# A change to a kernel

A Trainium2 kernel in raw Bass. Each change is traced through the code before it is run; then its result is given, and at the end why.

## The kernel

This version passes the check below. Parts that the changes do not touch are left out, as marked.

~~~python
from contextlib import ExitStack
import concourse.bass as bass
from concourse import mybir
from concourse.alu_op_type import AluOpType as ALU
ACT = mybir.ActivationFunctionType
AX = mybir.AxisListType
F32 = mybir.dt.float32
BF16 = mybir.dt.bfloat16
F16 = mybir.dt.float16
U8 = mybir.dt.uint8
U16 = mybir.dt.uint16
P = 128
B = 8
D = 256
DC = D // P
T = B * P
EPS = 1e-5
NEG = -1.0e30
FAR = -3.0e38
HF = 512
NH = T // HF
CH, CI = 16, 8
# ... lines 23 to 25 left out
NB0 = -(-F0 // P)
LAST0 = F0 - (NB0 - 1) * P
GROUP = 32
E1, I1, NG1, TKG, K1 = 32, 128, 8, 3, 4
CAP = -(-5 * T // (4 * E1))
SLOTS = E1 * CAP
SC = SLOTS // P
# ... lines 33 to 39 stand in the diff
    with ctx:
        def sb(name, shape, dt=F32):
            return ctx.enter_context(nc.sbuf_tensor(name, shape, dt))
        sems = {}
        def S(name):
            if name not in sems:
                sems[name] = ctx.enter_context(nc.semaphore(name))
            return sems[name]
        X = sb("X", [P, B, D])
        xn = sb("xn", [P, B, D])
# ... lines 50 to 56 stand in the diff
        identh = sb("identh", [P, P], F16)
        causal = sb("causal", [P, P], BF16)
        chgroup = sb("chgroup", [P, P])
        before = sb("before", [P, P], BF16)
        onesb = sb("onesb", [P, P], BF16)
        slot_iota = sb("slot_iota", [P, CAP])
        bbc = sb("bbc", [P, 5, D])
        small = sb("small", [P, NSMALL])
        skip = small[:, 0:1]
        bcol = small[:, 1:13].rearrange("p (a w) -> p a w", a=3)
        bias0 = small[:, 13:29]
        ebias = small[:, 29:61]
# ... lines 69 to 74 stand in the diff
        veps = sb("veps", [P, B])
# ... lines 76 to 82 stand in the diff
        W1 = R1[:, 0:DC * F0].rearrange("p (c f) -> p c f", c=DC)
# ... lines 84 to 104 stand in the diff
        ub = R2[:, 6144:8192].rearrange("p (b d) -> p b d", b=B)
        wb = R2[:, 12288:14336].rearrange("p (b d) -> p b d", b=B)
        hid = R2[:, 0:1024].rearrange("p (n t) -> p n t", n=2)
        hg = R2[:, 1024:2048].rearrange("p (n t) -> p n t", n=2)
# ... lines 109 to 112 left out
        sel = wr0[:, 0:F0 // 2].bitcast(BF16)
# ... lines 114 to 146 left out
        VP = sb("VP", [P, 4096])
        VS = VP[:, :].rearrange("p (b h e) -> p b h e", b=B, h=16)
# ... lines 149 to 170 left out
        EW16 = [two_experts(t_) for t_ in (
# ... lines 172 to 175 left out
            wr0,
            PT[:, :, :].rearrange("p a k -> p (a k)"))]
        PS = ctx.enter_context(nc.psum_tensor("PS", [P, 8, 512], F32))
# ... lines 179 to 202 stand in the diff
                return [(4 * (4 * gh + j) + 2 * rp + k, 32 * (2 * rp + k), 24, 4 * gh + j)
                        for k in range(2) for j in range(4)]
            return [(8 * (u % 2) + 2 * j + k, 64 * k, 48, 4 * (u % 2) + j) for k in range(2) for j in range(4)]
        def mask_of(c, b):
            return xmask[:, b, :] if c is CROSS else causal[:, :]
        def kv_head(c, h):
            return h // 4 if c["n"] == "ax" else h
# ... lines 210 to 252 stand in the diff
            load(b2cat[:, :], A["b2"], "b_e0")
            load(m8[:, :], A["masks"], "b_ax")
# ... lines 255 to 270 stand in the diff
            sp.wait_ge(S("stored"), 16 * B)
        @block.gpsimd
        def _(pool):
            chain = [0]
            def link(ins):
                chain[0] += 1
                ins.then_inc(S("pool_chain"), 1)
                pool.wait_ge(S("pool_chain"), chain[0])
# ... lines 279 to 297 left out
                g.tensor_tensor(X[:, b, :], X[:, b, :], bbc[:, c["ob"], :], ALU.add).then_inc(S("x_biased"), 1)
            def spreads(c, stage, then=None):
                upb = c["upb"]
                U = upb * B
# ... lines 302 to 311 left out
                            g.tensor_tensor(c["LM"][:, t % 3, 4 * k:4 * k + 4, :],
                                            mx[:, t % 4, 4 * k:4 * k + 4].unsqueeze(2).broadcast_to([P, 4, P]),
                                            mask_of(c, t // upb).unsqueeze(1).broadcast_to([P, 4, P]),
                                            ALU.subtract).then_inc(S("att_lm"), 1)
# ... lines 316 to 327 left out
            g.tensor_scalar(negidb[:, :], ident[:, :], -1.0, None, ALU.mult).then_inc(S("const"), 1)
# ... lines 329 to 331 left out
            g.tensor_copy(identh[:, :], ident[:, :]).then_inc(S("const"), 1)
            band(chgroup, chgroup[:, :].rearrange("p (a i) -> p a i", a=CH), 0, CI - 1,
                 [[-CI, CH], [0, CI]]).then_inc(S("const"), 1)
            link(g.memset(onesb[:, :], 1.0))
            g.affine_select(out=before[:, :], in_=onesb[:, :], compare_op=ALU.is_ge, fill=0.0, base=-1,
                            pattern=[[1, P]], channel_multiplier=-1).then_inc(S("const"), 1)
            g.iota(slot_iota[:, :], pattern=[[1, CAP]], base=-1000, channel_multiplier=0,
                   allow_small_or_imprecise_dtypes=True).then_inc(S("const"), 1)
            for b in range(B):
# ... lines 341 to 347 stand in the diff
                for m in range(DC):
                    v = xnT[:, m, :].rearrange("p (b c) -> p b c", b=B)[:, :, h * CI:(h + 1) * CI]
                    k = ctxT[:, m, :].rearrange("p (b c) -> p b c", b=B)[:, :, h * CI:(h + 1) * CI]
                    g.tensor_tensor(kv[:, h % 2, m, :].rearrange("p (b i j) -> p b i j", b=B, i=CI),
                                    v.unsqueeze(3).broadcast_to([P, B, CI, CI]),
                                    k.unsqueeze(2).broadcast_to([P, B, CI, CI]),
                                    ALU.mult).then_inc(S("kv_ready"), 1)
# ... lines 355 to 364 left out
            for half in range(NH):
                pool.wait_ge(S("xn16_hi"), half + 1)
                ts = slice(half * HF, (half + 1) * HF)
# ... lines 368 to 389 left out
            for j in range(NH * DC):
                half, ic = divmod(j, DC)
# ... lines 392 to 400 left out
        def _(act):
            s = nc.scalar
            chain = [0]
            def link(ins):
                chain[0] += 1
                ins.then_inc(S("act_chain"), 1)
                act.wait_ge(S("act_chain"), chain[0])
            def xnt(stage, b):
# ... lines 409 to 444 stand in the diff
                        if u >= 2:
                            act.wait_ge(S("att_t1"), past(c, "t1") + u - 1)
                        w = P if cross else 2 * P
                        s.activation(nT[:, u % 2, 0:w], bank(5, w), ACT.Copy).then_inc(S("att_nT"), 1)
                    u = t - 9
                    if 0 <= u < U and u % upb == upb - 1:
                        b = u // upb
                        act.wait_ge(S("att_t2"), past(c, "t2") + b + 1)
                        if b >= 2:
                            act.wait_ge(S("att_proj"), past(c, "proj") + b - 1)
                        s.activation(attT[:, b % 2, :, :], bank(6, 256).rearrange("p (c t) -> p c t", c=DC),
                                     ACT.Copy).then_inc(S("att_attT"), 1)
# ... lines 457 to 462 stand in the diff
                        if u >= 4:
                            act.wait_ge(S("att_pv"), past(c, "pv") + u - 3)
                        for k in range(2):
                            s.activation(PTm[:, u % 4, 4 * k:4 * k + 4, :],
                                         bank(2 + (2 * u + k) % 3).rearrange("p (h q) -> p h q", h=4),
                                         ACT.Exp, scale=c["sc"]).then_inc(S("att_exp"), 1)
# ... lines 469 to 474 stand in the diff
            for half in range(NH):
                act.wait_ge(S("xnT_ready"), 2 * B + (half + 1) * B // NH)
                ts = slice(half * HF, (half + 1) * HF)
                s.activation(xn16[:, 0, :, ts], xnT[:, :, ts], ACT.Copy).then_inc(S("xn16_hi"), 1)
# ... lines 479 to 494 left out
            for i in range(NH * NB0):
# ... lines 496 to 499 left out
                act.wait_ge(S("up0_ps"), i + 1)
                if i >= 2:
# ... lines 502 to 507 stand in the diff
            s.activation(rs1, bank(2, B * E1).rearrange("p (b e) -> p b e", b=B), ACT.Sigmoid).then_inc(S("score1"), 1)
            for b in range(B):
# ... lines 510 to 550 left out
        def _(dve):
            v = nc.vector
            chain = [0]
            def link(ins):
                chain[0] += 1
                ins.then_inc(S("dve_chain"), 1)
                dve.wait_ge(S("dve_chain"), chain[0])
            def variance(b):
                link(v.bn_stats(stats[:, b, :], X[:, b, :]))
                v.bn_aggr(mv[:, b, :], stats[:, b, :]).then_inc(S("var_ready"), 1)
            def add_to_x(b, src):
                x = X[:, b, :]
                v.tensor_tensor(x, x, src, ALU.add).then_inc(S("x_updated"), 1)
            def update(b, stage, src):
                add_to_x(b, src)
                if stage < 5:
                    dve.wait_ge(S("x_updated"), stage * B + b + 1)
                    variance(b)
            def normalise(stage, b):
# ... lines 570 to 621 stand in the diff
                        dve.wait_ge(S("att_t1"), past(c, "t1") + u + 1)
                        r = rec[:, u % 2, :]
                        if cross:
# ... lines 625 to 627 left out
                            to = att[:, b % 2, gh * P:(gh + 1) * P].rearrange("p (j r k d) -> p j r k d", j=4, r=2, k=2)[:, :, rp]
                        else:
                            o = bank(7, 2 * P).rearrange("p (k j e) -> p j k e", j=4, k=2)
                            r = r.rearrange("p (j k) -> p j k", j=4)
                            to = att[:, b % 2, u % 2 * P:(u % 2 + 1) * P].rearrange("p (j k d) -> p j k d", j=4, k=2)
# ... lines 633 to 644 left out
                    if t < U:
                        dve.wait_ge(S("att_s"), past(c, "s") + t + 1)
                        if t >= 4:
                            dve.wait_ge(S("att_lm"), past(c, "lm") + 2 * (t - 3))
# ... lines 649 to 651 left out
                    if done:
                        dve.wait_ge(S("x_updated"), stage * B + b + 1)
                        variance(b)
# ... lines 655 to 662 stand in the diff
                                       ALU.mult).then_inc(S("ub"), 1)
            for b in range(B):
                dve.wait_ge(S("skip_ps"), b + 1)
                v.tensor_tensor(wb[:, b, :], CT[:, b, :], bank(4 + b % 2, 256), ALU.mult).then_inc(S("wb_ready"), 1)
# ... lines 667 to 710 left out
            for i in range(NH * NB0):
# ... lines 712 to 725 left out
                if i % NB0 == NB0 - 1:
                    half = i // NB0
                    dve.wait_ge(S("down0"), i + 1)
                    for t in range(4):
                        b = 4 * half + t
                        dve.wait_ge(S("x_flat"), b + 1)
# ... lines 732 to 737 stand in the diff
            link(v.memset(mk1[:, :, E1:36], NEG))
            dve.wait_ge(S("score1"), 1)
            link(v.tensor_tensor(sb1, rs1, ebias[:, :].unsqueeze(1).broadcast_to([P, B, E1]), ALU.add))
# ... lines 741 to 839 left out
        def _(pe):
            PRODUCTS = ((0, 0), (0, 1), (1, 0))
            def mm(o_, l, r, start, stop):
                return nc.tensor.matmul(o_, l, r, start=start, stop=stop)
# ... lines 844 to 846 left out
            def keep_busy(n):
                w = ident[:, :].bitcast(BF16)
                for _ in range(n):
                    mm(bank(7, 256), w[:, 0:P], w, True, True)
            def xnt(stage, b):
                i = stage * B + b
                pe.wait_ge(S("ln_done"), i + 1)
                if b >= 2:
                    pe.wait_ge(S("xnT_ready"), i - 1)
# ... lines 856 to 891 stand in the diff
                            pe.wait_ge(S("att_mx"), past(c, "mx") + 2 * u + k - 1)
                        mm(bank(k), identb[:, :], m_.unsqueeze(1).broadcast_to([P, 4, P]), True, False)
                def scores(u):
                    ts = slice(u // upb * P, (u // upb + 1) * P)
                    for j in range(4):
                        for k in range(2):
                            _, row, rows, idx = unit_heads(c, u)[4 * k + j]
# ... lines 899 to 910 left out
                def scores_by_key(u):
                    ts = slice(u // upb * P, (u // upb + 1) * P)
                    for j in range(4):
                        for k in range(2):
                            _, row, rows, idx = unit_heads(c, u)[4 * k + j]
                            ins = mm(PS[:, 2 + (2 * u + k) % 3, j * P:(j + 1) * P], c["KS"][row:row + rows, idx, ts],
                                     QS[row:row + rows, idx, ts], False, j == 3)
                    ins.then_inc(S("att_st"), 1)
                def pv(u):
                    b = u // upb
                    pe.wait_ge(S("att_exp"), past(c, "exp") + 2 * u + 2)
                    for k in range(2):
# ... lines 923 to 943 stand in the diff
                    if 0 <= t - 2 < U:
                        less_max(t - 2)
                        scores_by_key(t - 2)
                    if 5 <= t < U + 5:
                        pe.wait_ge(S("att_nT"), past(c, "nT") + t - 4)
                    if turned_x:
                        pe.wait_ge(S("xnT_ready"), (stage + 1) * B + turned_x)
# ... lines 951 to 974 left out
                    if 0 <= u < U and u % upb == upb - 1:
                        b = u // upb
                        pe.wait_ge(S("att_attT"), past(c, "attT") + min((t - 7) // upb, B))
                        if projected:
                            pe.wait_ge(S("x_updated"), stage * B + projected)
                        for cc in range(DC):
# ... lines 981 to 990 stand in the diff
                if b >= 2:
                    pe.wait_ge(S("wb_ready"), b - 1)
                mm(bank(4 + b % 2, 256), chgroup[:, :], ub[:, b, :], True, True).then_inc(S("skip_ps"), 1)
            pe.wait_ge(S("toe_loaded"), 16)
# ... lines 995 to 1030 left out
            def up(i):
                half, blk = divmod(i, NB0)
                m = P if blk < NB0 - 1 else LAST0
                ts = slice(half * HF, (half + 1) * HF)
# ... lines 1035 to 1045 left out
            def down(i):
                half, blk = divmod(i, NB0)
# ... lines 1048 to 1061 left out
            up(0)
            up(1)
            for i in range(n0):
# ... lines 1065 to 1070 stand in the diff
            for b in range(B):
                for dc in range(DC):
                    ins = mm(PS[:, 2, b * E1:(b + 1) * E1], xnT[:, dc, b * P:(b + 1) * P], rwT[:, dc, :], dc == 0, dc == 1)
            ins.then_inc(S("score1_ps"), 1)
            WT = WTs[1]
            pe.wait_ge(S("w_s1"), 16)
            for j in range(NH * DC):
                half, ic = divmod(j, DC)
                ts = slice(half * HF, (half + 1) * HF)
# ... lines 1080 to 1176 left out
def lay_out(a):
    import numpy as np
    def wt(*ws):
# ... lines 1180 to 1183 left out
    def by_rows(w):
        return w.T.reshape(DC, P, -1).transpose(1, 0, 2)
    def attn(n):
        return wt(a[f"{n}_Wq"], a[f"{n}_Wk"], a[f"{n}_Wv"], a[f"{n}_Wo"])
    small = np.zeros((P, NSMALL), np.float32)
# ... lines 1189 to 1194 left out
    small[:, 29:61] = a["L1_ffn_e_bias"]
    small[:, 61:93] = by_rows(a["L0_ffn_centroids"]).reshape(P, DC * NR)
    small[:, 93:157] = by_rows(a["L1_ffn_router_w"]).reshape(P, DC * E1)
# ... lines 1198 to 1203 stand in the diff
    rows[:, 2] = a["L1_attn_bo"]
    rows[:, 3, 0:64] = a["L1_xattn_bv"]
    rows[:, 4] = a["L1_xattn_bo"]
    toe = np.zeros((P, CH, D), np.float32)
# ... lines 1208 to 1214 left out
    sel = np.zeros((3, GROUP, F0), np.uint16)
# ... lines 1216 to 1219 left out
    return dict(
        x=a["x"].transpose(1, 0, 2), ctx=a["ctx_2048"].transpose(1, 0, 2),
        ctxT=a["ctx_2048"].reshape(T, DC, P).transpose(2, 1, 0),
# ... lines 1223 to 1226 left out
        small=small, rows=rows, toe=toe, sel=sel.reshape(3 * GROUP, F0),
# ... lines 1228 to 1230 left out
        experts=np.concatenate([gate, up, a["L1_ffn_W_down"].transpose(1, 0, 2)], axis=2))
# ... lines 1232 to 1246 left out
~~~

## The check

Each version is built for the chip and then run in the instruction-level simulator with its race detector on. The run must end, and the outputs must be finite and agree with the reference within bounds. A version can fail by a data race, a semaphore race, a deadlock, NaN or inf, wrong values, a read of memory that it has not written, or a refusal by the build. The simulator fills memory that was never written with NaN and refuses most reads of bytes that still belong to an earlier tile.

## Change 1, to the kernel above

~~~diff
--- before.py
+++ after.py
@@ -33,7 +33,7 @@
 SCALE1 = 2.5
 ESPAN = [(0, 11), (11, 22), (22, 32)]
 WRING = 16
-NSMALL = 157 + NB0
+NSMALL = 157 + NB0 + 2 * DC * 64
 NMASK = B * P + P
 def decoder_kernel(nc, A, out):
     ctx = ExitStack()
@@ -50,7 +50,8 @@
         xnT = sb("xnT", [P, DC, T])
         CT = sb("CT", [P, B, D])
         ctxT = sb("ctxT", [P, DC, T])
-        wr0 = sb("wr0", [P, 2048])
+        wr0 = sb("wr0", [P, 2064])
+        VX = sb("VX", [P, B, 64])
         WTs = [sb(f"WT{i}", [P, 4, DC, D]) for i in range(2)]
         ident = sb("ident", [P, P])
         identb = sb("identb", [P, P], BF16)
@@ -69,6 +70,7 @@
         cenT = small[:, 61:93].rearrange("p (c e) -> p c e", c=DC)
         rwT = small[:, 93:157].rearrange("p (c e) -> p c e", c=DC)
         b1col = small[:, 157:157 + NB0]
+        wkv = small[:, 157 + NB0:].rearrange("p (w c e) -> p w c e", w=2, c=DC)
         stats = sb("stats", [P, B, 6])
         mv = sb("mv", [P, B, 2])
         rstd = sb("rstd", [P, B])
@@ -76,7 +78,6 @@
         mhalf = sb("mhalf", [P, 1])
         mx = sb("mx", [P, 4, 8], BF16)
         rec = sb("rec", [P, 2, 8])
-        nT = sb("nT", [P, 2, 2 * P])
         negidb = sb("negidb", [P, P], BF16)
         b2cat = sb("b2cat", [NE0, D])
         R1 = sb("R1", [P, DC * F0 + NB0 * D])
@@ -84,21 +85,28 @@
         W2 = R1[:, DC * F0:DC * F0 + NB0 * D].rearrange("p (k d) -> p k d", k=NB0)
         EW = R1[:, 0:WRING * 3 * D].rearrange("p (e w) -> p e w", e=WRING)
         R2 = sb("R2", [P, 16384])
-        pair = R2[:, 0:4096].bitcast(F16).rearrange("p (s c t) -> p s c t", s=4, c=DC)
+        def four_parts(t):
+            return t.bitcast(F16).rearrange("p (s c t) -> p s c t", s=4, c=DC)
+        pair0 = four_parts(R1[:, 8192:12288])
+        pair1 = four_parts(R2[:, 0:4096])
         PTm = R2[:, 0:4096].rearrange("p (n h q) -> p n h q", n=4, h=8)
         QS = R2[:, 4096:8192].bitcast(F16).rearrange("p (g t) -> p g t", g=8)
         KSa = R1[:, 4096:8192].bitcast(F16).rearrange("p (g t) -> p g t", g=8)
         KSb = R2[:, 8192:12288].bitcast(F16).rearrange("p (g t) -> p g t", g=8)
-        VC = R2[:, 12288:12288 + B * 272].rearrange("p (b w) -> p b w", b=B)
+        KSx = R1[:, 8192:12288].bitcast(F16).rearrange("p (g t) -> p g t", g=8)
+        kx = R1[0:64, 0:1024].bitcast(F16).rearrange("p (s t) -> p s t", s=2)
+        qx = CT[:, :, :].rearrange("p b d -> p (b d)").bitcast(F16).rearrange("p (s c t) -> p s c t", s=2, c=DC)
+        VCz = wr0[:, 0:2064]
+        VC = VCz[:, 16:2064].rearrange("p (b h e) -> p b h e", b=B, h=8)
         Toe = R2[:, 8192:12288].rearrange("p (h l) -> p h l", h=CH)
         xmask = R2[:, 14464:14464 + B * P // 2].bitcast(BF16).rearrange("p (b k) -> p b k", b=B)
         att = R2[:, 14976:14976 + 2 * D].rearrange("p (n d) -> p n d", n=2)
         attT = R2[:, 15488:15488 + 2 * D].rearrange("p (n c t) -> p n c t", n=2, c=DC)
         m8 = R2[:, 16000:16000 + NMASK // 4].bitcast(U8)
+        nT = R2[:, 13824:14336].rearrange("p (n q) -> p n q", n=2)
         mk8 = m8[:, 0:B * P].rearrange("p (b k) -> p b k", b=B)
         mq8 = m8[:, B * P:B * P + P]
         LMs = R2[:, 12288:13824].bitcast(BF16).rearrange("p (n h k) -> p n h k", n=3, h=8)
-        LMx = wr0[:, 0:1536].bitcast(BF16).rearrange("p (n h k) -> p n h k", n=3, h=8)
         kv = R2[:, 0:2048].rearrange("p (n c t) -> p n c t", n=2, c=DC)
         zb = R2[:, 2048:4096].rearrange("p (n t) -> p n t", n=4)
         oT = R2[:, 4096:6144].rearrange("p (c t) -> p c t", c=DC)
@@ -179,24 +187,18 @@
         def bank(i, n=512, parts=P):
             return PS[0:parts, i, 0:n]
         qk_scr = [nc.dram_tensor(f"qk_scr{i}", (4, D, T), F16, kind="Internal").ap() for i in range(3)]
-        SELF0 = dict(n="a0", LM=LMs, H=16, dv=16, upb=2, wt=0, sc=0.25, qb=0, vb=None, ob=0, KS=KSa)
-        SELF1 = dict(n="a1", LM=LMs, H=16, dv=16, upb=2, wt=1, sc=0.25, qb=1, vb=1, ob=2, KS=KSb)
-        CROSS = dict(n="ax", LM=LMx, H=32, dv=8, upb=4, wt=0, sc=float(8.0 ** -0.5), qb=2, vb=3, ob=4, KS=KSb)
+        SELF0 = dict(n="a0", pair=pair0, LM=LMs, H=16, dv=16, upb=2, wt=0, sc=0.25, qb=0, vb=None, ob=0, KS=KSa)
+        SELF1 = dict(n="a1", pair=pair1, LM=LMs, H=16, dv=16, upb=2, wt=1, sc=0.25, qb=1, vb=1, ob=2, KS=KSb)
+        CROSS = dict(n="ax", LM=LMs, H=32, dv=8, upb=4, wt=0, sc=float(8.0 ** -0.5), qb=2, vb=3, ob=4, KS=KSx)
         ATTENTIONS = [SELF0, SELF1, CROSS]
         def past(c, event):
             total = 0
             for a in ATTENTIONS[:ATTENTIONS.index(c)]:
                 units = a["upb"] * B
-                total += {"qk_ps": jobs(a), "qk_hi": jobs(a), "qk": jobs(a),
-                          "stacked": 16 * 12 * (2 if a is CROSS else 1), "parked": 16 * 4,
+                total += {"qk_ps": 2 * 4, "qk_hi": 2 * 4, "qk": 2 * 4, "stacked": 16 * 12, "parked": 16 * 4,
                           "s": units, "st": units, "pv": units, "nT": units, "t1": units, "att": units,
                           "lm": 2 * units, "mx": 2 * units, "exp": 2 * units}.get(event, B)
             return total
-        def jobs(c):
-            return NH * (3 if c is CROSS else 4)
-        def job_list(c):
-            one = [(0, 0), (0, 1), (1, 0)] + ([] if c is CROSS else [(1, 1)])
-            return [(half, w, cc) for half in range(NH) for w, cc in one]
         def unit_heads(c, u):
             if c is CROSS:
                 gh, rp = divmod(u % 4, 2)
@@ -210,43 +212,52 @@
         def turned(stage, b):
             if stage in (1, 4, 5):
                 return PS[:, 5, 256:512]
-            return bank({0: 0, 2: 4, 3: 0}[stage] + b % 2, 256)
+            return bank((2 if stage == 3 and b < 4 else {0: 6, 2: 4, 3: 6}[stage]) + b % 2, 256)
         GE = 4
         NGR = E1 // GE
         GS = GE * CAP
         block = ctx.enter_context(nc.Block())
         @block.sync
         def _(sp):
-            tot = {}
             def load(dst, src, sem, **kw):
-                tot[sem] = tot.get(sem, 0) + 16
                 sp.dma_start(dst, src, **kw).then_inc(S(sem), 16)
             for b in range(B):
                 load(X[:, b, :], A["x"][:, b, :], f"x_loaded{b}")
-            load(Toe[:, :, :], A["toe"], "toe_loaded")
-            load(CT[:, :, :], A["ctx"], "ctx_loaded")
-            load(ctxT[:, :, :], A["ctxT"], "ctx_loaded")
-            load(sel[0:96, :].bitcast(U16), A["sel"], "sel_ready")
-            load(WTs[1][:, :, :, :], A["wt_a1"], "w_a1")
-            def stack(c):
-                scr = qk_scr[ATTENTIONS.index(c)]
+            load(ctxT[:, :, :], A["ctxT"], "ctxT_loaded")
+            def stack_rows(scr, to, parts, c, half, sem):
                 dv = c["dv"]
                 tiles = 4 if c is CROSS else 2
                 pitch = P // tiles
+                ts = slice(half * HF, (half + 1) * HF)
+                for tile in range(tiles):
+                    for term, part in enumerate(parts):
+                        row = pitch * tile + dv * term
+                        if to is KSx:
+                            src = scr[part, 0:64, ts].rearrange("(g d) t -> d g t", g=8)
+                        else:
+                            src = scr[part, :, ts].rearrange("(g s d) t -> s d g t", g=8, s=tiles)[tile]
+                        sp.dma_start(to[row:row + dv, :, ts], src).then_inc(S(sem), 16)
+            def stack(c):
+                scr = qk_scr[ATTENTIONS.index(c)]
                 for half in range(NH):
                     ts = slice(half * HF, (half + 1) * HF)
+                    sp.wait_ge(S("att_qk_hi"), past(c, "qk_hi") + 4 * (half + 1))
+                    sp.wait_ge(S("att_qk"), past(c, "qk") + 4 * (half + 1))
+                    for part in range(4):
+                        sp.dma_start(scr[part, :, ts].rearrange("(c p) t -> p c t", p=P),
+                                     c["pair"][:, part, :, ts]).then_inc(S(f"att_parked{half}"), 16)
                     sp.wait_ge(S(f"att_parked{half}"), past(c, "parked") + 64)
-                    for tile in range(tiles):
-                        for w, parts in ((0, (0, 0, 1)), (1, (2, 3, 2))):
-                            for term, part in enumerate(parts):
-                                row = pitch * tile + dv * term
-                                if w == 1 and c is CROSS:
-                                    src = scr[part, 0:64, ts].rearrange("(g d) t -> d g t", g=8)
-                                else:
-                                    src = scr[part, :, ts].rearrange("(g s d) t -> s d g t", g=8, s=tiles)[tile]
-                                dst = (QS, c["KS"])[w]
-                                sp.dma_start(dst[row:row + dv, :, ts], src).then_inc(S(f"att_stacked{half}"), 16)
+                    stack_rows(scr, QS, (0, 0, 1), c, half, f"att_stacked{half}")
+                    stack_rows(scr, c["KS"], (2, 3, 2), c, half, f"att_stacked{half}")
             stack(SELF0)
+            load(Toe[:, :, :], A["toe"], "toe_loaded")
+            load(CT[:, :, :], A["ctx"], "ctx_loaded")
+            load(sel[0:96, :].bitcast(U16), A["sel"], "sel_ready")
+            load(WTs[1][:, :, :, :], A["wt_a1"], "w_a1")
+            sp.wait_ge(S("kx_lo"), NH)
+            for part in range(2):
+                sp.dma_start(qk_scr[2][2 + part, 0:64, :], kx[:, part, :]).then_inc(S("kx_parked"), 16)
+            sp.wait_ge(S("kx_parked"), 32)
             sp.wait_ge(S("att_st"), 2 * B)
             load(W1[:, :, :], A["w1"], "w_e0")
             load(W2[:, :, :], A["w2"], "w_e0")
@@ -255,16 +266,33 @@
             sp.wait_ge(S("att_proj"), B)
             load(WTs[0][:, :, :, :], A["wt_ax"], "w_ax")
             stack(SELF1)
+            sp.wait_ge(S("w16_hi"), 2 * NH * NB0)
+            sp.wait_ge(S("w16_lo"), 2 * NH * NB0)
+            for half in range(NH):
+                stack_rows(qk_scr[2], KSx, (2, 3, 2), CROSS, half, f"kx_stacked{half}")
+            def expert(e):
+                sl = e % WRING
+                load(EW[:, sl, :], A["experts"][:, e, :], f"ew{sl // GE}")
+            for e in range(10):
+                expert(e)
+            for half in range(NH):
+                ts = slice(half * HF, (half + 1) * HF)
+                sp.wait_ge(S("qx_hi"), 2 * (half + 1))
+                sp.wait_ge(S("qx_lo"), 2 * (half + 1))
+                for part in range(2):
+                    sp.dma_start(qk_scr[2][part, :, ts].rearrange("(c p) t -> p c t", p=P),
+                                 qx[:, part, :, ts]).then_inc(S(f"qx_parked{half}"), 16)
+                sp.wait_ge(S(f"qx_parked{half}"), 32)
+                sp.wait_ge(S("att_st"), past(CROSS, "st") - B * (1 - half))
+                stack_rows(qk_scr[2], QS, (0, 0, 1), CROSS, half, f"qx_stacked{half}")
             sp.wait_ge(S("att_proj"), 2 * B)
             load(WTs[1][:, :, :, :], A["wt_s1"], "w_s1")
-            for e in range(E1):
-                if e == WRING:
-                    stack(CROSS)
+            sp.wait_ge(S("att_st"), past(CROSS, "st") + 4 * B)
+            for e in range(10, E1):
                 if e >= WRING and e % GE == 0:
                     sp.wait_ge(S("cwA_lo"), (e - WRING) // GE + 1)
                     sp.wait_ge(S("cwB_lo"), (e - WRING) // GE + 1)
-                sl = e % WRING
-                load(EW[:, sl, :], A["experts"][:, e, :], f"ew{sl // GE}")
+                expert(e)
             for b in range(B):
                 sp.wait_ge(S("x_updated"), 5 * B + b + 1)
                 sp.dma_start(out[:, b, :], X[:, b, :]).then_inc(S("stored"), 16)
@@ -341,7 +369,7 @@
                 add_row(SELF0, 0, b)
             spreads(SELF0, 0)
             pool.wait_ge(S("xnT_ready"), 2 * B)
-            pool.wait_ge(S("ctx_loaded"), 32)
+            pool.wait_ge(S("ctxT_loaded"), 16)
             for h in range(CH):
                 if h >= 2:
                     pool.wait_ge(S("conv_done"), 2 * (h - 1))
@@ -409,36 +437,36 @@
                 act.wait_ge(S("xnT_ps"), stage * B + b + 1)
                 s.activation(xnT[:, :, b * P:(b + 1) * P], turned(stage, b).rearrange("p (c t) -> p c t", c=DC),
                              ACT.Copy).then_inc(S("xnT_ready"), 1)
-            def park(c, half):
-                scr = qk_scr[ATTENTIONS.index(c)]
-                ts = slice(half * HF, (half + 1) * HF)
-                act.wait_ge(S("att_qk_hi"), past(c, "qk_hi") + (half + 1) * jobs(c) // NH)
-                act.wait_ge(S("att_qk"), past(c, "qk") + (half + 1) * jobs(c) // NH)
-                for part in range(4):
-                    if c is CROSS and part >= 2:
-                        act.dma_start(scr[part, 0:64, ts], pair[0:64, part, 0, ts]).then_inc(S(f"att_parked{half}"), 16)
-                    else:
-                        act.dma_start(scr[part, :, ts].rearrange("(c p) t -> p c t", p=P),
-                                      pair[:, part, :, ts]).then_inc(S(f"att_parked{half}"), 16)
+            def prepare(c, stage):
+                act.wait_ge(S("small"), 16)
+                i = 0
+                for half in range(NH):
+                    for b in range(4 * half, 4 * half + 4):
+                        xnt(stage, b)
+                    for w in range(2):
+                        for cc in range(DC):
+                            i += 1
+                            act.wait_ge(S("att_qk_ps"), past(c, "qk_ps") + i)
+                            s.activation(c["pair"][:, 2 * w, cc, half * HF:(half + 1) * HF], bank(2 * w + cc), ACT.Identity,
+                                         bias=bcol[:, c["qb"], 2 * w + cc:2 * w + cc + 1]).then_inc(S("att_qk_hi"), 1)
+            def cross_keys():
+                for half in range(NH):
+                    act.wait_ge(S("kx_ps"), half + 1)
+                    s.activation(kx[:, 0, half * HF:(half + 1) * HF], bank(half, parts=64), ACT.Identity,
+                                 bias=bcol[0:64, 2, 2:3]).then_inc(S("kx_hi"), 1)
+            def cross_queries(half):
+                for cc in range(DC):
+                    act.wait_ge(S("qx_ps"), DC * half + cc + 1)
+                    s.activation(qx[:, 0, cc, half * HF:(half + 1) * HF], bank(2 * half + cc), ACT.Identity,
+                                 bias=bcol[:, 2, cc:cc + 1]).then_inc(S("qx_hi"), 1)
             def attention(c, stage):
                 n, H, dv, upb = c["n"], c["H"], c["dv"], c["upb"]
                 cross = n == "ax"
-                if not cross:
-                    for b in range(B):
-                        xnt(stage, b)
-                act.wait_ge(S("small"), 16)
-                for i, (half, w, cc) in enumerate(job_list(c)):
-                    m = 64 if cross and w else P
-                    act.wait_ge(S("att_qk_ps"), past(c, "qk_ps") + i + 1)
-                    s.activation(pair[0:m, 2 * w, cc, half * HF:(half + 1) * HF], bank(i % 4, parts=m), ACT.Identity,
-                                 bias=bcol[0:m, c["qb"], 2 * w + cc:2 * w + cc + 1]).then_inc(S("att_qk_hi"), 1)
-                    if i == jobs(c) // NH:
-                        park(c, 0)
-                park(c, 1)
                 U = upb * B
-                for half in range(NH):
-                    act.wait_ge(S(f"att_parked{half}"), past(c, "parked") + 64)
-                for t in range(U + 16):
+                if c is SELF1:
+                    act.wait_ge(S("att_parked0"), past(c, "parked") + 64)
+                    act.wait_ge(S("att_parked1"), past(c, "parked") + 64)
+                for t in range(U + 17):
                     u = t - 5
                     if 0 <= u < U:
                         act.wait_ge(S("att_pv"), past(c, "pv") + u + 1)
@@ -457,6 +485,8 @@
                     u = t - 15
                     if 0 <= u < U and u % upb == upb - 1:
                         xnt(stage + 1, u // upb)
+                    if c is SELF1 and t in (U // 2 + 16, U + 16):
+                        cross_queries((t - 16) // U)
                     u = t - 2
                     if 0 <= u < U:
                         act.wait_ge(S("att_st"), past(c, "st") + u + 1)
@@ -469,6 +499,8 @@
             act.dma_start(WTs[0][:, :, :, :], A["wt_a0"]).then_inc(S("w_a0"), 16)
             act.dma_start(small[:, :], A["small"]).then_inc(S("small"), 16)
             act.dma_start(bbc[:, :, :], A["rows"]).then_inc(S("rows"), 16)
+            prepare(SELF0, 0)
+            cross_keys()
             attention(SELF0, 0)
             for b in range(B):
                 xnt(2, b)
@@ -502,6 +534,7 @@
                     act.wait_ge(S("hg"), i - 1)
                 s.activation(hid[0:m, i % 2, :], bank(i % 2, parts=m), ACT.Relu,
                              bias=b1col[0:m, blk:blk + 1]).then_inc(S("hid"), 1)
+            prepare(SELF1, 3)
             attention(SELF1, 3)
             attention(CROSS, 4)
             act.wait_ge(S("score1_ps"), 1)
@@ -570,52 +603,74 @@
                 dve.wait_ge(S("rstd"), stage * B + b + 1)
                 v.tensor_scalar(xn[:, b, :], X[:, b, :], mv[:, b, 0:1], rstd[:, b:b + 1], ALU.subtract,
                                 ALU.mult).then_inc(S("ln_done"), 1)
-            for b in range(B):
+            for b in range(6):
                 dve.wait_ge(S(f"x_loaded{b}"), 16)
                 variance(b)
-            for b in range(B):
+            for b in range(4):
                 normalise(0, b)
+            for b in range(6, B):
+                dve.wait_ge(S(f"x_loaded{b}"), 16)
+                variance(b)
+            for b in range(4, B):
+                normalise(0, b)
+            def prepare(c):
+                dv = c["dv"]
+                if c is SELF0:
+                    v.memset(VS[:, :, :, dv:2 * dv], 1.0)
+                dve.wait_ge(S("rows"), 16)
+                dve.wait_ge(S("small"), 16)
+                i = 0
+                for half in range(NH):
+                    ts = slice(half * HF, (half + 1) * HF)
+                    for w in range(2):
+                        for cc in range(DC):
+                            i += 1
+                            dve.wait_ge(S("att_qk_hi"), past(c, "qk_hi") + i)
+                            v.scalar_tensor_tensor(c["pair"][:, 2 * w + 1, cc, ts], bank(2 * w + cc),
+                                                   bcol[:, c["qb"], 2 * w + cc:2 * w + cc + 1],
+                                                   c["pair"][:, 2 * w, cc, ts], ALU.add, ALU.subtract).then_inc(S("att_qk"), 1)
+                    for b in range(4 * half, 4 * half + 4):
+                        dve.wait_ge(S("att_v_ps"), past(c, "v_ps") + b + 1)
+                        to = VS[:, b, :, 0:dv]
+                        of = bank(4 + b % 2, D).rearrange("p (h e) -> p h e", h=16)
+                        if c["vb"] is None:
+                            v.tensor_copy(to, of).then_inc(S("att_v"), 1)
+                        else:
+                            v.tensor_tensor(to, of, bbc[:, c["vb"], :].rearrange("p (h e) -> p h e", h=16),
+                                            ALU.add).then_inc(S("att_v"), 1)
+            def cross_keys():
+                for half in range(NH):
+                    ts = slice(half * HF, (half + 1) * HF)
+                    dve.wait_ge(S("kx_hi"), half + 1)
+                    v.scalar_tensor_tensor(kx[:, 1, ts], bank(half, parts=64), bcol[0:64, 2, 2:3], kx[:, 0, ts],
+                                           ALU.add, ALU.subtract).then_inc(S("kx_lo"), 1)
+                dve.wait_ge(S("vx_ps"), 1)
+                v.tensor_tensor(VX[:, :, :], bank(2).rearrange("p (b e) -> p b e", b=B),
+                                bbc[:, 3, 0:64].unsqueeze(1).broadcast_to([P, B, 64]), ALU.add).then_inc(S("vx"), 1)
+            def cross_values():
+                link(v.memset(VCz, 0.0))
+                v.memset(VC[:, :, :, 8:16], 1.0).then_inc(S("vc"), 1)
+                dve.wait_ge(S("vx"), 1)
+                v.tensor_copy(VC[:, :, :, 0:8], VX[:, :, :].rearrange("p b (h e) -> p b h e", h=8)).then_inc(S("vc"), 1)
+                dve.wait_ge(S("b_ax"), 16)
+                link(v.tensor_tensor(xmask[:, :, :], mk8[:, :, :],
+                                     mq8[:, :].unsqueeze(1).broadcast_to([P, B, P]), ALU.max))
+                v.tensor_scalar(xmask[:, :, :], xmask[:, :, :], NEG, None, ALU.mult).then_inc(S("xmask"), 1)
+            def cross_queries(half):
+                for cc in range(DC):
+                    dve.wait_ge(S("qx_hi"), DC * half + cc + 1)
+                    v.scalar_tensor_tensor(qx[:, 1, cc, half * HF:(half + 1) * HF], bank(2 * half + cc),
+                                           bcol[:, 2, cc:cc + 1], qx[:, 0, cc, half * HF:(half + 1) * HF],
+                                           ALU.add, ALU.subtract).then_inc(S("qx_lo"), 1)
             def attention(c, stage):
                 n, H, dv, upb = c["n"], c["H"], c["dv"], c["upb"]
                 cross = n == "ax"
-                if c is SELF0:
-                    v.memset(VS[:, :, :, dv:2 * dv], 1.0)
-                if cross:
-                    link(v.memset(VC, 0.0))
-                    v.memset(VC[:, :, 16:272].rearrange("p b (h e) -> p b h e", h=8)[:, :, :, 8:16], 1.0)
-                dve.wait_ge(S("rows"), 16)
-                dve.wait_ge(S("small"), 16)
-                if cross:
-                    dve.wait_ge(S("b_ax"), 16)
-                    link(v.tensor_tensor(xmask[:, :, :], mk8[:, :, :],
-                                         mq8[:, :].unsqueeze(1).broadcast_to([P, B, P]), ALU.max))
-                    v.tensor_scalar(xmask[:, :, :], xmask[:, :, :], NEG, None, ALU.mult).then_inc(S("xmask"), 1)
-                for i, (half, w, cc) in enumerate(job_list(c)):
-                    m = 64 if cross and w else P
-                    ts = slice(half * HF, (half + 1) * HF)
-                    dve.wait_ge(S("att_qk_hi"), past(c, "qk_hi") + i + 1)
-                    v.scalar_tensor_tensor(pair[0:m, 2 * w + 1, cc, ts], bank(i % 4, parts=m),
-                                           bcol[0:m, c["qb"], 2 * w + cc:2 * w + cc + 1],
-                                           pair[0:m, 2 * w, cc, ts], ALU.add, ALU.subtract).then_inc(S("att_qk"), 1)
-                nkv = 8 if cross else 16
-                for b in range(B):
-                    dve.wait_ge(S("att_v_ps"), past(c, "v_ps") + b + 1)
-                    if cross:
-                        to = VC[:, b, 16:272].rearrange("p (h e) -> p h e", h=8)[:, :, 0:dv]
-                    else:
-                        to = VS[:, b, :, 0:dv]
-                    of = bank(4 + b % 2, nkv * dv).rearrange("p (h e) -> p h e", h=nkv)
-                    if c["vb"] is None:
-                        v.tensor_copy(to, of).then_inc(S("att_v"), 1)
-                    else:
-                        v.tensor_tensor(to, of, bbc[:, c["vb"], 0:nkv * dv].rearrange("p (h e) -> p h e", h=nkv),
-                                        ALU.add).then_inc(S("att_v"), 1)
                 U = upb * B
                 if cross:
                     dve.wait_ge(S("xmask"), 1)
                 else:
                     dve.wait_ge(S("const"), 4)
-                for t in range(U + 14):
+                for t in range(U + 17):
                     u = t - 7
                     if 0 <= u < U:
                         b = u // upb
@@ -655,8 +710,12 @@
                     u = t - 13
                     if 0 <= u < U and u % upb == upb - 1:
                         normalise(stage + 1, u // upb)
+                    if c is SELF1 and t in (U // 2 + 16, U + 16):
+                        cross_queries((t - 16) // U)
+            prepare(SELF0)
+            cross_keys()
             attention(SELF0, 0)
-            dve.wait_ge(S("ctx_loaded"), 32)
+            dve.wait_ge(S("ctx_loaded"), 16)
             dve.wait_ge(S("ln_done"), 2 * B)
             for b in range(B):
                 v.scalar_tensor_tensor(ub[:, b, :], xn[:, b, :], skip[:, 0:1], CT[:, b, :], ALU.mult,
@@ -732,6 +791,8 @@
                         update(b, 2, bank(4 + t, 256))
             for b in range(4, B):
                 normalise(3, b)
+            prepare(SELF1)
+            cross_values()
             attention(SELF1, 3)
             attention(CROSS, 4)
             v.memset(gs1[:, :, NG1:13], NEG)
@@ -856,36 +917,71 @@
                 for cc in range(DC):
                     ins = tr(turned(stage, b)[:, cc * P:(cc + 1) * P], xn[:, b, cc * P:(cc + 1) * P])
                 ins.then_inc(S("xnT_ps"), 1)
+            def prepare(c, stage):
+                WT = WTs[c["wt"]]
+                if stage == 3:
+                    pe.wait_ge(S("hid"), NH * NB0)
+                    pe.wait_ge(S("hg"), NH * NB0)
+                i = 0
+                for half in range(NH):
+                    if stage == 3 and half:
+                        pe.wait_ge(S("x_updated"), 3 * B)
+                    for b in range(4 * half, 4 * half + 4):
+                        xnt(stage, b)
+                    if half == 0:
+                        pe.wait_ge(S(f"w_{c['n']}"), 16)
+                    pe.wait_ge(S("xnT_ready"), stage * B + 4 * half + 4)
+                    for w in range(2):
+                        for cc in range(DC):
+                            i += 1
+                            if half:
+                                pe.wait_ge(S("att_qk"), past(c, "qk") + i - 4)
+                            for dc in range(DC):
+                                ins = mm(bank(2 * w + cc), WT[:, w, dc, cc * P:(cc + 1) * P],
+                                         xnT[:, dc, half * HF:(half + 1) * HF], dc == 0, dc == 1)
+                            ins.then_inc(S("att_qk_ps"), 1)
+                    if stage == 3 and half == 0:
+                        pe.wait_ge(S("x_updated"), 3 * B)
+                    for b in range(4 * half, 4 * half + 4):
+                        if b >= 2:
+                            pe.wait_ge(S("att_v"), past(c, "v") + b - 1)
+                        for dc in range(DC):
+                            ins = mm(bank(4 + b % 2, D), xnT[:, dc, b * P:(b + 1) * P], WT[:, 2, dc, :], dc == 0, dc == 1)
+                        ins.then_inc(S("att_v_ps"), 1)
+            def cross_keys():
+                pe.wait_ge(S("ctxT_loaded"), 16)
+                pe.wait_ge(S("small"), 16)
+                for half in range(NH):
+                    pe.wait_ge(S("att_qk"), 4 + half + 1)
+                    for dc in range(DC):
+                        ins = mm(bank(half, parts=64), wkv[:, 0, dc, :], ctxT[:, dc, half * HF:(half + 1) * HF], dc == 0, dc == 1)
+                    ins.then_inc(S("kx_ps"), 1)
+                pe.wait_ge(S("att_qk"), 7)
+                for b in range(B):
+                    for dc in range(DC):
+                        ins = mm(PS[:, 2, b * 64:(b + 1) * 64], ctxT[:, dc, b * P:(b + 1) * P], wkv[:, 1, dc, :], dc == 0, dc == 1)
+                ins.then_inc(S("vx_ps"), 1)
+            def cross_queries(half):
+                pe.wait_ge(S("w_ax"), 16)
+                pe.wait_ge(S("xnT_ready"), 4 * B + 4 * (half + 1))
+                for cc in range(DC):
+                    for dc in range(DC):
+                        ins = mm(bank(2 * half + cc), WTs[0][:, 0, dc, cc * P:(cc + 1) * P],
+                                 xnT[:, dc, half * HF:(half + 1) * HF], dc == 0, dc == 1)
+                    ins.then_inc(S("qx_ps"), 1)
             def attention(c, stage):
                 n, H, dv, upb = c["n"], c["H"], c["dv"], c["upb"]
                 cross = n == "ax"
                 WT = WTs[c["wt"]]
-                if not cross:
-                    for b in range(B):
-                        xnt(stage, b)
-                pe.wait_ge(S(f"w_{n}"), 16)
-                src = ctxT if cross else xnT
-                pe.wait_ge(S("xnT_ready"), stage * B + B)
-                for i, (half, w, cc) in enumerate(job_list(c)):
-                    m = 64 if cross and w else P
-                    if i >= 4:
-                        pe.wait_ge(S("att_qk"), past(c, "qk") + i - 3)
-                    for dc in range(DC):
-                        ins = mm(bank(i % 4, parts=m), WT[:, w, dc, cc * P:cc * P + m],
-                                 (src if w else xnT)[:, dc, half * HF:(half + 1) * HF], dc == 0, dc == 1)
-                    ins.then_inc(S("att_qk_ps"), 1)
-                for b in range(B):
-                    if b >= 2:
-                        pe.wait_ge(S("att_v"), past(c, "v") + b - 1)
-                    w = 64 if cross else D
-                    for dc in range(DC):
-                        ins = mm(bank(4 + b % 2, w), src[:, dc, b * P:(b + 1) * P], WT[:, 2, dc, 0:w], dc == 0, dc == 1)
-                    ins.then_inc(S("att_v_ps"), 1)
-                per_half = 384 if cross else 192
                 def mask(u):
                     b = u // upb
                     if u % (upb * B // NH) == 0:
-                        pe.wait_ge(S(f"att_stacked{u // (upb * B // NH)}"), past(c, "stacked") + per_half)
+                        half = u // (upb * B // NH)
+                        if cross:
+                            pe.wait_ge(S(f"kx_stacked{half}"), 16 * 12)
+                            pe.wait_ge(S(f"qx_stacked{half}"), 16 * 12)
+                        else:
+                            pe.wait_ge(S(f"att_stacked{half}"), past(c, "stacked") + 16 * 12)
                     m_ = mask_of(c, b)
                     for k in range(2):
                         if u >= 1:
@@ -923,21 +1019,27 @@
                         for j in range(4):
                             h = unit_heads(c, u)[4 * k + j][0]
                             if cross:
-                                w = 16 + 32 * kv_head(c, h) - 16 * k
-                                ins = mm(PS[32 * j:32 * j + 32, 5, 0:P], VC[:, b, w:w + 32],
+                                w = 256 * b + 16 + 32 * kv_head(c, h) - 16 * k
+                                ins = mm(PS[32 * j:32 * j + 32, 5, 0:P], VCz[:, w:w + 32],
                                          PTm[:, u % 4, 4 * k + j, :], k == 0, k == 1)
                             else:
                                 ins = mm(PS[32 * j:32 * j + 32, 5, k * P:(k + 1) * P], VS[:, b, h, :],
                                          PTm[:, u % 4, 4 * k + j, :], True, True)
                     ins.then_inc(S("att_pv"), 1)
                 U = upb * B
-                pe.wait_ge(S("att_v"), past(c, "v") + B)
-                pe.wait_ge(S("const"), 5)
-                keep_busy(140 if cross else 60)
                 if cross:
                     pe.wait_ge(S("xmask"), 1)
+                    pe.wait_ge(S("vc"), 2)
+                    pe.wait_ge(S("qx_lo"), 4)
+                else:
+                    pe.wait_ge(S("att_v"), past(c, "v") + B)
+                    pe.wait_ge(S("att_qk"), past(c, "qk") + 8)
+                pe.wait_ge(S("const"), 5)
+                if c is SELF0:
+                    pe.wait_ge(S("kx_lo"), NH)
+                    pe.wait_ge(S("vx"), 1)
                 projected = turned_x = 0
-                for t in range(U + 15):
+                for t in range(U + 16):
                     if t < U:
                         mask(t)
                         scores(t)
@@ -981,10 +1083,13 @@
                             ins = mm(PS[:, 6, 256:512], attT[:, b % 2, cc, :], WT[:, 3, cc, :], cc == 0, cc == 1)
                         ins.then_inc(S("att_proj"), 1)
                         projected += 1
+                    if c is SELF1 and t in (U // 2 + 15, U + 15):
+                        cross_queries((t - 15) // U)
             pe.wait_ge(S("const"), 1)
             keep_busy(32)
+            prepare(SELF0, 0)
+            cross_keys()
             attention(SELF0, 0)
-            pe.wait_ge(S("ctx_loaded"), 32)
             pe.wait_ge(S("const"), 6)
             for b in range(B):
                 pe.wait_ge(S("ub"), b + 1)
@@ -1065,6 +1170,7 @@
                 if i + 2 < n0:
                     up(i + 2)
                 down(i)
+            prepare(SELF1, 3)
             attention(SELF1, 3)
             attention(CROSS, 4)
             pe.wait_ge(S("xnT_ready"), 6 * B)
@@ -1198,6 +1304,7 @@
     b1 = np.zeros(NB0 * P, np.float32)
     b1[0:F0] = np.concatenate([a["L0_ffn_shared_b1"].ravel(), a["L0_ffn_routed_b1"].ravel()])
     small[:, 157:157 + NB0] = b1.reshape(NB0, P).T
+    small[:, 157 + NB0:] = np.stack([by_rows(a["L1_xattn_Wk"]), by_rows(a["L1_xattn_Wv"])], axis=1).reshape(P, -1)
     rows = np.zeros((P, 5, D), np.float32)
     rows[:, 0] = a["L0_attn_bo"]
     rows[:, 1] = a["L1_attn_bv"]
~~~

### Trace

1. Hunks in order.
 - NSMALL +256 columns; wr0 2048→2064; new VX [P,8,64]; new view `wkv`; `nT` moves into R2[13824:14336].
 - `pair` becomes pair0 (R1[8192:12288]) and pair1 (R2[0:4096]). KSx is in R1[8192:12288], kx in R1[0:64,0:1024], qx in CT, VC in wr0. LMx is dropped for LMs.
 - `past` counts become 8 per attention; `turned` banks become 6/7, and 2/3 for stage 3 with b<4.
 - SP queue: parking moves here, loads are reordered, the kx, qx and KSx stackings are new, and experts 0..9 load early.
 - Pool waits on ctxT_loaded. ACT, DVE and PE gain prepare, cross_keys, cross_queries and (DVE) cross_values; loops lengthen to U+17, U+17 and U+16. `lay_out` fills wkv.

2. Space. small +1024 B, wr0 +64 B, VX +2048 B, nT −2048 B: net +1088 B per partition. F0 is left out, so no total can be formed. R1 must already hold 16*3*256 = 12288 columns for EW, which covers KSx and pair0.

3. SELF0 prepare. PE puts b 0..3 in banks 6,7; each b≥2 waits `xnT_ready` i-1, so bank 6 is copied before b=2. QK uses banks 0..3, then v uses 4,5, with b=2 waiting att_v 1. Does DVE reach att_v? Its four scalar_tensor_tensor ops need only att_qk_hi 1..4, which ACT issues after its four xnt copies. In half 1, i=5 waits att_qk 1, i=8 waits 4: each bank is drained by both readers, since DVE follows ACT. No cycle.

4. cross_keys. Bank 0 waits att_qk 5, bank 1 waits 6, bank 2 waits 7: exactly the half-1 reads of those banks. VX fills 8*64 = 512 columns, one bank; each group ends before the next start flag, and the Trainium skill's PSUM page says that flag clears bits, not data. The first `mask` overwrites banks 0,1: closed by `pe.wait_ge(S("kx_lo"), NH)`, `vx` 1 and att_qk 8. Operand wkv waits `small`, ctxT waits `ctxT_loaded`.

5. R1 reuse. kx is parked after kx_lo 2, and SP waits kx_parked 32 before W1 overwrites it. pair0 is parked to 64 per half before W2. W1 also waits att_st 16, the last SELF0 read of KSa. KSx overwrites W2 only after `w16_hi` and `w16_lo` reach 2*NH*NB0; their increments are in left-out lines. Experts 0..9 fill 0..7680, below 8192. Expert 10 spans 7680..8448, but waits att_st past 32 plus 32 = 64, all cross key scores.

6. Does pair1 collide with PTm in R2[0:4096]? ACT in SELF1 waits att_parked0 and att_parked1 at 64+64 before any exp. SELF0 needs no such wait because pair0 is in R1. hid and hg also lie in R2[0:2048]; PE waits hid and hg totals, and QK matmuls follow the last down on PE. The tensor engine page says matmuls complete in program order, so ACT's first pair1 write follows the last down, and with it DVE's reads of hg, for which down has waited.

7. Stage 3 banks. b 0..3 use banks 2,3 after the hg wait, while DVE may still read banks 4..7 through `update(b, 2, bank(4 + t, 256))`. For this overlap ln_done for b 0..3 has to come before DVE's final updates; the loop `for b in range(4, B): normalise(3, b)` shows the first four are elsewhere. No cycle visible.

8. nT in R2[13824:14336]: wb ends at 14336, so they overlap. DVE writes wb only after its SELF0 loop, which waits att_t1 for every unit, so PE's nT reads are done. LMs ends at 13824 and xmask starts at 14464: disjoint. LMs reuse by CROSS: pool's first write needs cross maxima, hence PE scores issued after SELF1's last less_max.

9. VC in wr0. Offsets: w = 256b+16+32kv−16k. First k=1, b=0, kv=0: column 0, zeros. At b=7, kv=7, k=0: 1792+16+224 = 2032, ending at 2064 exactly. A k=1 slice at kv=0 of a later b starts in the previous head's zero half. Writer: link(memset), ones, copy of VX; PE waits vc 2. Earlier sel reads precede SELF1's PE work, which DVE has already waited on. Later EW16 writers of wr0 are left out; ACT's own loop waits every att_pv.

10. cross_queries, half 0. PE t=23, ACT and DVE t=24. PE needs xnT_ready 36, b=3 of stage 4: ACT's `u = t - 15` gives u=7 at t=22, earlier in its stream. PE's projection waits attT min((23−7)//2, 8) = 8 if active at t=23; ACT copies u=15 at t=24, before its cross_queries. No cross wait forms a loop there.
 Half 1: PE t=31 needs 40, ACT copies b=7 at t=30, then t=32 reads. Banks 0,1 at t=23: the last maxima were read before pool produced the last LM. Banks 2,3 at t=31: pv(15) waited att_exp of units through 15. CROSS's first mask waits qx_lo 4.

11. QS overwrite. Half 0 waits att_st 32−8 = 24: sixteen SELF0 units plus SELF1 units 0..7, exactly b 0..3 whose columns are 0..511. Half 1 waits 32. qx in CT is written after the convolution's CT reads, ordered through x_updated to PE and on to SELF1. Stacking is 4*3 = 12 transfers, 192, as PE's `16 * 12`; each kx/qx wait is for a complete total. The DMA page says only the full count means landed, and parked totals 32 and 64 are full.

12. Removed waits. `ctx_loaded` now has only CT; DVE waits 16, pool waits ctxT_loaded 16, and PE's conv reads Toe under toe_loaded. Toe loads into R2[8192:12288], unused in SELF0. keep_busy in attention went with no semaphore. `wkv` layout: by_rows gives [P,2,64], stacked on axis 1, matching (w c e); the shape orientation of Wk sits in left-out inputs.

13. Longer loops. At t=47 in CROSS every `0 <= u < U` guard is false; the turned_x wait is 48, reached by ACT at t=46. DVE's `done` assignment is left out.

14. Weighing. No fault follows from printed lines. Residual risks are total SBUF (+1088 B), hidden w16 counts and hidden wr0 users. The riskiest new access is the early QS restacking during SELF1, closed by `sp.wait_ge(S("att_st"), past(CROSS, "st") - B * (1 - half))`. The forecast is a pass.

Verdict before the run: it passes the check (chance of passing: 69 in 100).

### Result

The version passed the check. It also gave the right result on a Trainium2 chip.

## Why change 1 passed

A near version failed with a data race:

~~~text
RaceCondition: Single-core race (core 0)
WRITE(R2) without proper synchronization with prior op READ(R2) that updates att_parked1 to 16, but this WRITE only waited on att_parked1 >= 0. The prior op is SDMA packets on HWDGE queue of SP (qSPDynamicHW) engines 0,1,2,3,4,5,6,7,8,9,10,11,12,13,14,15 (#25 on engine 0).
Prior Instruction I-82 :  SP DMACopy wait:S[att_qk]>=8 out=[dt.float16@qk_scr0_set+512:[[1024, 128], [131072, 2], [1, 512]]] in=[dt.float16@R2_set+512:[[32768, 128], [1024, 2], [1, 512]]] queue=qSPDynamicHW mode=Copy oob_is_err=True cce_op=AluOpType.bypass single_packet=False ant_dge_precooked=True  update:S[att_parked1]+=16
[cut]
~~~

From that version to this one:

~~~diff
--- before.py
+++ after.py
@@ -86,5 +86,8 @@
         EW = R1[:, 0:WRING * 3 * D].rearrange("p (e w) -> p e w", e=WRING)
         R2 = sb("R2", [P, 16384])
-        pair = R2[:, 0:4096].bitcast(F16).rearrange("p (s c t) -> p s c t", s=4, c=DC)
+        def four_parts(t):
+            return t.bitcast(F16).rearrange("p (s c t) -> p s c t", s=4, c=DC)
+        pair0 = four_parts(R1[:, 8192:12288])
+        pair1 = four_parts(R2[:, 0:4096])
         PTm = R2[:, 0:4096].rearrange("p (n h q) -> p n h q", n=4, h=8)
         QS = R2[:, 4096:8192].bitcast(F16).rearrange("p (g t) -> p g t", g=8)
@@ -185,6 +188,6 @@
             return PS[0:parts, i, 0:n]
         qk_scr = [nc.dram_tensor(f"qk_scr{i}", (4, D, T), F16, kind="Internal").ap() for i in range(3)]
-        SELF0 = dict(n="a0", LM=LMs, H=16, dv=16, upb=2, wt=0, sc=0.25, qb=0, vb=None, ob=0, KS=KSa)
-        SELF1 = dict(n="a1", LM=LMs, H=16, dv=16, upb=2, wt=1, sc=0.25, qb=1, vb=1, ob=2, KS=KSb)
+        SELF0 = dict(n="a0", pair=pair0, LM=LMs, H=16, dv=16, upb=2, wt=0, sc=0.25, qb=0, vb=None, ob=0, KS=KSa)
+        SELF1 = dict(n="a1", pair=pair1, LM=LMs, H=16, dv=16, upb=2, wt=1, sc=0.25, qb=1, vb=1, ob=2, KS=KSb)
         CROSS = dict(n="ax", LM=LMs, H=32, dv=8, upb=4, wt=0, sc=float(8.0 ** -0.5), qb=2, vb=3, ob=4, KS=KSx)
         ATTENTIONS = [SELF0, SELF1, CROSS]
@@ -243,5 +246,5 @@
                     for part in range(4):
                         sp.dma_start(scr[part, :, ts].rearrange("(c p) t -> p c t", p=P),
-                                     pair[:, part, :, ts]).then_inc(S(f"att_parked{half}"), 16)
+                                     c["pair"][:, part, :, ts]).then_inc(S(f"att_parked{half}"), 16)
                     sp.wait_ge(S(f"att_parked{half}"), past(c, "parked") + 64)
                     stack_rows(scr, QS, (0, 0, 1), c, half, f"att_stacked{half}")
@@ -445,5 +448,5 @@
                             i += 1
                             act.wait_ge(S("att_qk_ps"), past(c, "qk_ps") + i)
-                            s.activation(pair[:, 2 * w, cc, half * HF:(half + 1) * HF], bank(2 * w + cc), ACT.Identity,
+                            s.activation(c["pair"][:, 2 * w, cc, half * HF:(half + 1) * HF], bank(2 * w + cc), ACT.Identity,
                                          bias=bcol[:, c["qb"], 2 * w + cc:2 * w + cc + 1]).then_inc(S("att_qk_hi"), 1)
             def cross_keys():
@@ -461,4 +464,7 @@
                 cross = n == "ax"
                 U = upb * B
+                if c is SELF1:
+                    act.wait_ge(S("att_parked0"), past(c, "parked") + 64)
+                    act.wait_ge(S("att_parked1"), past(c, "parked") + 64)
                 for t in range(U + 17):
                     u = t - 5
@@ -621,7 +627,7 @@
                             i += 1
                             dve.wait_ge(S("att_qk_hi"), past(c, "qk_hi") + i)
-                            v.scalar_tensor_tensor(pair[:, 2 * w + 1, cc, ts], bank(2 * w + cc),
+                            v.scalar_tensor_tensor(c["pair"][:, 2 * w + 1, cc, ts], bank(2 * w + cc),
                                                    bcol[:, c["qb"], 2 * w + cc:2 * w + cc + 1],
-                                                   pair[:, 2 * w, cc, ts], ALU.add, ALU.subtract).then_inc(S("att_qk"), 1)
+                                                   c["pair"][:, 2 * w, cc, ts], ALU.add, ALU.subtract).then_inc(S("att_qk"), 1)
                     for b in range(4 * half, 4 * half + 4):
                         dve.wait_ge(S("att_v_ps"), past(c, "v_ps") + b + 1)
~~~

The weak place is the parking reads of the hi/lo parts beside `PTm`, which is `R2[:, 0:4096]`. Query/key stacking starts PE's first mask with only `att_stacked0`. That implies `att_parked0` is full, but says nothing of half 1; `att_stacked1` is awaited only at unit 8. PE issues `mask(8)` before `scores_by_key(6)`, so the exps of units 0 to 5 could write `PTm` while half 1 is still being read.

The near version had one `pair` in `R2[:, 0:4096]` and no `att_parked` wait on ACT. Its message names that read: a copy to `qk_scr0_set+512` (SELF0, half 1, part 0) raising `att_parked1` to 16, against a write to R2 that waited on `att_parked1 >= 0`. The cut message does not name the writer; likely it is SELF0's first exp, because part 0 and `PTm` slot 0 are both `R2[:, 0:1024]`.

This version moves SELF0's parts to `R1[:, 8192:12288]`, which SP reloads only after its own parked waits of 64. SELF1 keeps R2, and ACT waits for 64+64 = 128 on both semaphores before any exp. The earlier kernel had the same wait, `act.wait_ge(S(f"att_parked{half}"), past(c, "parked") + 64)`, before its loop.

The rule is the message's; the DMA page agrees that only the full count means the data landed.

The trace in hindsight. The forecast was right. Step 6 decided it: it asked whether `pair1` collides with `PTm` and closed it with ACT's two waits at 64+64, and with `pair0` in R1 for SELF0. Step 5 supplied the R1 half. Recounted and correct: 1088 B, `att_st` 24 and 64, 12 transfers of 16 = 192, column end 2064, `xnT_ready` 36 and 40. Among the steps resting on left-out lines: the SBUF total in 2, the `w16` increments in 5, early normalisation in 7, other `wr0` users in 9, PE's projection guard in 10, DVE's `done` in 13. The pass settles these for the simulator, and the chip gave the right result.

To carry over. When DMA parking of a buffer moves to another queue and that buffer shares bytes with a later scratch tile, check that the scratch tile's writer waits for the full count of every half's read, not only the half that lets it start.
